# A change to a kernel

A Trainium2 kernel in Tile. Each change is traced through the code before it is run; then its result is given, and at the end why.

## The inputs

From the reference program:

~~~python
kernel_name = 'mk_gnn_preln_d1_gnn_r8_3109e3'
_drawn_inputs = setup_inputs
def setup_inputs(seed: int=0):
    np.random.seed(seed)
    _w = jnp.asarray
    def _rec_inputs():
        import jax
        import jax.numpy as jnp
        _gk = jax.random.key(seed)
        x = -0.0003713 + 1 * jax.random.normal(jax.random.fold_in(_gk, 1), (6250, 256), jnp.float32)
        _s = jax.random.randint(jax.random.fold_in(_gk, 2), (100000,), 0, 6250, jnp.int32)
        _d = jax.random.randint(jax.random.fold_in(_gk, 3), (100000,), 0, 6250, jnp.int32)
        _loop = jnp.arange(6250, dtype=jnp.int32)
        src = jnp.concatenate([_s, _d, _loop])
        dst = jnp.concatenate([_d, _s, _loop])
        _o = jnp.argsort(dst, stable=True)
        src = src[_o]
        dst = dst[_o]
        edge_attr_65 = 0.000166551 + 1.00014 * jax.random.normal(jax.random.fold_in(_gk, 11), (206250, 65), jnp.float32)
        return (x, src, dst, edge_attr_65)
    x, src, dst, edge_attr_65 = _rec_inputs()
    def _L0_gnn_setup():
        import jax, jax.numpy as jnp
        import numpy as np
        N_NODES = 6250
        N_EDGES = 100000
        D = 256
        F_EDGE = 64
        LN_EPS = 1e-05
        key = jax.random.key(seed)
        ks = jax.random.split(key, 12)
        s = 0.05
        return {'x': jax.random.normal(ks[0], (N_NODES, D), jnp.float32), 'edge_index': jax.random.randint(ks[1], (2, N_EDGES), 0, N_NODES, jnp.int64), 'edge_attr': jax.random.normal(ks[2], (N_EDGES, F_EDGE + 1), jnp.float32), 'W_e1': jax.random.normal(ks[3], (D, F_EDGE), jnp.float32) * s, 'b_e1': jnp.zeros((D,), jnp.float32), 'W_e2': jax.random.normal(ks[4], (D, D), jnp.float32) * s, 'b_e2': jnp.zeros((D,), jnp.float32), 'W_le': jax.random.normal(ks[5], (D, D), jnp.float32) * s, 'b_le': jnp.zeros((D,), jnp.float32), 'W_g1': jax.random.normal(ks[6], (D, D), jnp.float32) * s, 'b_g1': jnp.zeros((D,), jnp.float32), 'ln_g': jnp.ones((D,), jnp.float32), 'ln_b': jnp.zeros((D,), jnp.float32), 'W_g2': jax.random.normal(ks[7], (D, D), jnp.float32) * s, 'b_g2': jnp.zeros((D,), jnp.float32)}
    _L0_gnn_all = _L0_gnn_setup()
    _L0_gnn_in = {k: v for k, v in _L0_gnn_all.items() if k in ('W_e1', 'b_e1', 'W_e2', 'b_e2', 'W_le', 'b_le', 'W_g1', 'b_g1', 'ln_g', 'ln_b', 'W_g2', 'b_g2')}
    del _L0_gnn_all
    return {'x': x, 'src': src, 'dst': dst, 'edge_attr_65': edge_attr_65, 'L0_gnn_W_e1': _L0_gnn_in['W_e1'], 'L0_gnn_b_e1': _L0_gnn_in['b_e1'], 'L0_gnn_W_e2': _L0_gnn_in['W_e2'], 'L0_gnn_b_e2': _L0_gnn_in['b_e2'], 'L0_gnn_W_le': _L0_gnn_in['W_le'], 'L0_gnn_b_le': _L0_gnn_in['b_le'], 'L0_gnn_W_g1': _L0_gnn_in['W_g1'], 'L0_gnn_b_g1': _L0_gnn_in['b_g1'], 'L0_gnn_ln_g': _L0_gnn_in['ln_g'], 'L0_gnn_ln_b': _L0_gnn_in['ln_b'], 'L0_gnn_W_g2': _L0_gnn_in['W_g2'], 'L0_gnn_b_g2': _L0_gnn_in['b_g2']}
def setup_inputs(seed=0):
    import zlib
    import numpy as np
    out = dict(_drawn_inputs(seed))
    spreads = {'L0_gnn_b_e1': (0.0, 2.0),
     'L0_gnn_b_e2': (0.0, 0.445),
     'L0_gnn_b_le': (0.0, 0.1),
     'L0_gnn_b_g1': (0.0, 2.0),
     'L0_gnn_ln_g': (1.0, 0.2),
     'L0_gnn_ln_b': (0.0, 0.1),
     'L0_gnn_b_g2': (0.0, 0.1)}
    factors = {'edge_attr_65': 4.079, 'L0_gnn_W_e1': 4.893}
    for name, (base, spread) in spreads.items():
        noise = np.random.default_rng([zlib.crc32(name.encode()), seed]).standard_normal(out[name].shape)
        drawn = base * np.exp(spread * noise) if base else spread * noise
        out[name] = jnp.asarray(drawn.astype(out[name].dtype))
    for name, factor in factors.items():
        out[name] = (out[name] * factor).astype(out[name].dtype)
    return out
~~~

## The kernel

This version passes the check below. Parts that the changes do not touch are left out, as marked.

~~~python
from collections import deque
from contextlib import ExitStack
import concourse.bass as bass
import concourse.tile as tile
from concourse import mybir
from concourse.masks import make_identity, make_lower_triangular
from concourse._compat import with_exitstack
F32 = mybir.dt.float32
I32 = mybir.dt.int32
AF = mybir.ActivationFunctionType
ALU = mybir.AluOpType
AX = mybir.AxisListType
PSUM = bass.MemoryType.PSUM
DRAM = bass.MemoryType.DRAM
P = 128
N = 6250
D = 256
F = 64
E = 206250
EPS = 1e-5
NW = -(-N // P)
S = 4
L = 6
W = 32
GE = S * L * P
NF = E // GE
NB = NF * L + 1
NT = NB * S
NG = NF + 1
NP = -(-NB // 2)
MARGIN = 768
DEG = E // N
LEAD = 22
LEAST = 1
SHRINK = 36
HG = 16
FEW = 6
QUIET = (0, 1)
TURN = 1
CH = 4
AHEAD = 10
assert DEG * N == E and NF * GE + S * P >= E
def group_of(b):
    return b // L
def blocks_of(g):
    return range(g * L, min((g + 1) * L, NB))
def windows_of(g):
    lo = (GE * g - MARGIN) // DEG
    hi = (GE * (g + 1) + MARGIN) // DEG
    return [w for w in range(NW) if w * P <= hi and (w + 1) * P > lo]
def groups_of(w):
    return [g for g in range(NG) if w in windows_of(g)]
def chunks():
    t = 0
    while t < NW:
        n = min(CH, N // P - t)
        if n <= 0:
            yield t, N - t * P, 1
            return
        yield t, P, n
        t += n
def spread_out(p):
    m = p - p % 16
    return [(a, b) for a, b in ((0, m), (m, p)) if a < b]
def rows(ap, t, p, n):
    return ap[t * P:t * P + p * n, :].rearrange("(t p) d -> p t d", p=p)
@with_exitstack
def gnn_kernel(ctx: ExitStack, tc: tile.TileContext, x, src_c, dst_c, dst_r, pol_c, raw_t, w_e1t, w_e2,
               w_let, w_g1t, w_g2t, vec_c, row_v, x_t, out):
    nc = tc.nc
    const = ctx.enter_context(tc.tile_pool(name="const", bufs=1))
    dram = ctx.enter_context(tc.tile_pool(name="dram", bufs=1, space=DRAM))
    hb_d = dram.tile([N, D], F32, name="hb_d")
    st_d = dram.tile([NW, 2, P], F32, name="st_d")
    def load(name, shape, src, eng):
        t = const.tile(shape, src.dtype, name=name)
        eng.dma_start(out=t, in_=src)
        return t
    def vec(w_t):
        return w_t.rearrange("(c p) n -> p c n", p=P)
    ident = const.tile([P, P], F32, name="ident")
    eps_t = const.tile([P, 1], F32, name="eps_t")
    zero_c = const.tile([P, 1], F32, name="zero_c")
    we1_s = const.tile([P, D], F32, name="we1_s")
    wc_s = const.tile([P, 2, D], F32, name="wc_s")
    bc_s = const.tile([P, 2, D], F32, name="bc_s")
    src_s = const.tile([P, NT], I32, name="src_s")
    pol_s = const.tile([P, NT], F32, name="pol_s")
    rel = const.tile([P, NT], F32, name="rel")
    base_b = const.tile([P, NG, S], F32, name="base_b")
    rowid = const.tile([P, NG], F32, name="rowid")
    rs_s = const.tile([P, NW], F32, name="rs_s")
    nm_s = const.tile([P, NW], F32, name="nm_s")
    iota_w = const.tile([P, W], F32, name="iota_w")
    iota_p = const.tile([P, P], F32, name="iota_p")
    mid = const.tile([P, NG], F32, name="mid")
    ones = const.tile([P, P], F32, name="ones")
    bad_i = const.tile([1, 1], I32, name="bad_i")
    def row_stats(pool, p, t, row_of, mv=None):
        if mv is None:
            mv = pool.tile([P, t, 2], F32, name=f"mv{t}")
        for i in range(t):
            st = pool.tile([P, 6], F32, name="st")
            nc.vector.bn_stats(st[:p], row_of(i))
            nc.vector.bn_aggr(mv[:p, i, :], st[:p])
        return mv
    def one_over_std(rs, mv, p):
        nc.scalar.activation(rs, mv[:p, :, 1], AF.Sqrt, bias=eps_t[:p])
        nc.vector.reciprocal(rs, rs)
    def finish_nodes(nd, ps, w, n):
        r = w * P
        def turn(a):
            pt = ps()
            for c in range(2):
                nc.tensor.transpose(pt[:, 0, c * P:c * P + n], a[:n, c * P:(c + 1) * P], ident[:n, :n])
            aT = nd.tile([P, 2, P], F32, name="aT")
            if n == P:
                nc.scalar.activation(aT, pt[:, 0, :].rearrange("p (c n) -> p c n", c=2), AF.Copy)
            else:
                for c in range(2):
                    nc.scalar.activation(aT[:, c, :n], pt[:, 0, c * P:c * P + n], AF.Copy)
            return aT
        def first(aT, bias_by_pe=False):
# ... lines 124 to 128 left out
            hs = nd.tile([P, D], F32, name="hs")
# ... lines 130 to 135 left out
            rs = nd.tile([P, 1], F32, name="rs1")
# ... lines 137 to 139 left out
        def second(hs):
            pt = ps()
            for c in range(2):
                nc.tensor.transpose(pt[:, 0, c * P:c * P + n], hs[:n, c * P:(c + 1) * P], ident[:n, :n])
            nT = nd.tile([P, 2, P], F32, name="nT")
            for c in range(2):
                nc.scalar.activation(nT[:, c, :n], pt[:, 0, c * P:c * P + n], AF.Relu, bias=lnb_s[:, c:c + 1],
                                     scale=lng_s[:, c:c + 1])
            return nT
        def third(nT, xt):
            po = ps()
            for c in range(2):
                nc.tensor.matmul(po[:n, 0, :], nT[:, c, :n], wg2_s[:, c, :], start=c == 0, stop=c == 1)
            ot = nd.tile([P, D], F32, name="ot")
            nc.vector.tensor_add(ot[:n], po[:n, 0, :], xt[:n])
            for i, (a, b) in enumerate(spread_out(n)):
                eng = nc.scalar if i else nc.sync
                eng.dma_start(out=out[bass.ds(r + a, b - a), :], in_=ot[a:b])
        def load_x():
            xt = nd.tile([P, D], F32, name="xt3")
            for a, b in spread_out(n):
                nc.sync.dma_start(out=xt[a:b], in_=x[bass.ds(r + a, b - a), :])
            return xt
        def offset(xt, c):
            h = slice(c * P, (c + 1) * P)
            nc.vector.scalar_tensor_tensor(xt[:n, h], xt[:n, h], zero_c[:n], bg2_b[:n, h], op0=ALU.add, op1=ALU.add)
        return turn, first, second, third, load_x, offset
    NU = 2 * NB
    fast = ExitStack()
    fast.enter_context(tc.manual_schedule())
    with fast:
        big = ExitStack()
        ld = big.enter_context(tc.tile_pool(name="ld", bufs=4))
        sel_p = big.enter_context(tc.tile_pool(name="sel", bufs=3))
        e1_p = big.enter_context(tc.tile_pool(name="e1", bufs=8))
        msg_p = big.enter_context(tc.tile_pool(name="msg", bufs=LEAD + 2))
        psz = big.enter_context(tc.tile_pool(name="psz", bufs=7, space=PSUM))
        psd = big.enter_context(tc.tile_pool(name="psd", bufs=1, space=PSUM))
        raw, sel, e1, hg, msg, ms = {}, {}, {}, {}, {}, {}
        pd = psd.tile([P, 2, D], F32, name="pd")
        def ps():
            return psz.tile([P, 2, D], F32, name="pz")
        def load_pair(q):
            if q < NP:
                raw[q] = ld.tile([P, 512], F32, name="raw")
                nc.sync.dma_start(out=raw[q], in_=raw_t[q])
        def first_layer(q):
            bs = [b for b in (2 * q, 2 * q + 1) if b < NB]
            if not bs:
                return
            for b in bs:
                e1[b] = e1_p.tile([P, 2, 512], F32, name="e1")
            pe = {}
            for c in range(2):
                for s, b in enumerate(bs):
                    pe[s, c] = ps().rearrange("p a b -> p (a b)")
                    nc.tensor.matmul(pe[s, c], we1_s[s * F:(s + 1) * F, c * P:(c + 1) * P],
                                     raw[q][s * F:(s + 1) * F, :], start=True, stop=True)
            for c in range(2):
                for s, b in enumerate(bs):
                    if s == c == 1:
                        nc.vector.tensor_scalar(e1[b][:, c, :], pe[s, c], be1_s[:, c:c + 1], 0.0, op0=ALU.add,
                                                op1=ALU.max)
                    else:
                        nc.scalar.activation(e1[b][:, c, :], pe[s, c], AF.Relu, bias=be1_s[:, c:c + 1])
            raw.pop(q)
        def plain(u):
            return u < LEAD and u % 3 == 1
        def edge_part(u):
            nonlocal last_z
            b, v = divmod(u, 2)
            pz = ps()
            for i in range(2):
                k = (2 * v + i) * P
                for c in range(2):
                    last_z = nc.tensor.matmul(pz[:, i, :], e1[b][:, c, k:k + P], wc_s[:, c, :], start=c == 0, stop=c == 1)
            msg[u] = msg_p.tile([P, 2, D], F32, name="msg")
            if plain(u):
                nc.scalar.activation(msg[u], pz, AF.Copy)
            else:
                nc.vector.tensor_add(msg[u], pz, bc_s)
            if v == 1:
                e1.pop(b)
        last_z = None
        sums = lambda last: None
        def by_two(q):
            return FEW <= q < NP - FEW
        def turn_of(q):
            if not by_two(q):
                if q + 2 < NP:
                    first_layer(q + 2)
                sums(q == NP - 1)
                load_pair(q + 4)
            elif q % 2 == 0:
                first_layer(q + 2)
                sums(False)
                first_layer(q + 3)
                load_pair(q + 4)
                load_pair(q + 5)
        def forward(u):
            edge_part(u)
            if u % 4 == TURN:
                turn_of(u // 4)
        nc.vector.memset(eps_t, EPS)
        nc.vector.memset(zero_c, 0.0)
        nc.vector.memset(ones, 1.0)
        nc.vector.memset(rs_s, 0.0)
        nc.vector.memset(nm_s, 0.0)
        for _ in range(9):
            nc.tensor.matmul(ps()[:, 0, :P], ones, ones, start=True, stop=True)
        make_identity(nc, ident)
        warm = const.tile([P, 1], F32, name="warm")
        nc.scalar.activation(warm, eps_t, AF.Sqrt, bias=eps_t)
        nc.scalar.dma_start(out=we1_s, in_=w_e1t)
        vecs = load("vecs", [P, 8], vec_c, nc.scalar)
        be1_s, be2_s, lng_s, lnb_s = (vecs[:, 2 * i:2 * i + 2] for i in range(4))
        load_pair(0)
        early = ExitStack()
        w0 = early.enter_context(tc.tile_pool(name="w0", bufs=1))
        wle_s = w0.tile([P, 2, D], F32, name="wle_s")
        nc.sync.dma_start(out=wle_s, in_=vec(w_let))
        we2_s = w0.tile([P, 2, D], F32, name="we2_s")
        nc.scalar.dma_start(out=we2_s, in_=vec(w_e2))
        nc.gpsimd.iota(iota_w, pattern=[[1, W]], base=0, channel_multiplier=0, allow_small_or_imprecise_dtypes=True)
        nc.gpsimd.iota(iota_p, pattern=[[1, P]], base=0, channel_multiplier=0, allow_small_or_imprecise_dtypes=True)
        nc.gpsimd.iota(mid, pattern=[[GE, NG]], base=GE // 2, channel_multiplier=0, allow_small_or_imprecise_dtypes=True)
        p32 = const.tile([P, 1], F32, name="p32")
        for j in range(S):
            nc.gpsimd.iota(p32[j * W:(j + 1) * W], pattern=[[0, 1]], base=0, channel_multiplier=1,
                           allow_small_or_imprecise_dtypes=True)
        full = NF * L * S
        dst_f = w0.tile([P, NT], F32, name="dst_f")
        be2_b = w0.tile([P, 2, P], F32, name="be2_b")
        with tc.tile_pool(name="p1", bufs=4) as p1, tc.tile_pool(name="p1x", bufs=11) as p1x:
            parts = list(chunks())
            xts, mvs = {}, {}
            units = iter(range(LEAD))
            def load_rows(k, halves=1):
                if k < len(parts):
                    t0, p, t = parts[k]
                    xts[k] = p1x.tile([P, CH, D], F32, name="xt")
                    h = t // halves
                    for i in range(halves):
                        for a, b in spread_out(p):
                            nc.sync.dma_start(out=xts[k][a:b, i * h:(i + 1) * h], in_=rows(x, t0 + i * h, p, h)[a:b])
            def stats(k, i0, i1):
                t0, p, t = parts[k]
                if i0 == 0:
                    mvs[k] = p1.tile([P, CH, 2], F32, name="mvx")
                for i in range(i0, min(i1, t)):
                    row_stats(p1, p, 1, lambda _: xts[k][:p, i, :], mvs[k][:, i:i + 1, :])
            def root(k):
                t0, p, t = parts[k]
                nc.scalar.activation(rs_s[:p, t0:t0 + t], mvs[k][:p, :t, 1], AF.Sqrt, bias=eps_t[:p])
            def nodes_out(k):
                t0, p, t = parts[k]
                rs, nm = rs_s[:p, t0:t0 + t], nm_s[:p, t0:t0 + t]
                nc.vector.reciprocal(rs, rs)
                nc.vector.scalar_tensor_tensor(nm, mvs[k][:p, :t, 0], -1.0, rs, op0=ALU.mult, op1=ALU.mult)
                xt = xts.pop(k)
                for i in range(t):
                    nc.scalar.activation(xt[:p, i, :], xt[:p, i, :], AF.Relu, bias=nm_s[:p, t0 + i:t0 + i + 1],
                                         scale=rs_s[:p, t0 + i:t0 + i + 1])
                hb = p1.tile([P, CH, D], F32, name="hb")
                for i in range(t):
                    nc.gpsimd.tensor_add(hb[:p, i, :], xt[:p, i, :], ble_b[:p])
                for a, b in spread_out(p):
                    nc.sync.dma_start(out=rows(hb_d, t0, p, t)[a:b], in_=hb[a:b, :t])
            def product():
                for k in range(2):
                    pw = ps()
                    for j in range(2):
                        nc.tensor.matmul(pw[:, 0, :], we2_s[:, j, k * P:(k + 1) * P], wle_s[:, j, :], start=j == 0,
                                         stop=j == 1)
                    if k:
                        nc.scalar.activation(wc_s[:, k, :], pw[:, 0, :], AF.Copy)
                    else:
                        nc.vector.tensor_copy(wc_s[:, k, :], pw[:, 0, :])
            def offset():
                pw = ps()
                for i in range(2):
                    for j in range(2):
                        nc.tensor.matmul(pw[:, i, :], be2_b[:, j, :], wle_s[:, j, :], start=j == 0, stop=j == 1)
                nc.scalar.activation(bc_s, pw, AF.Copy)
            load_pair(1)
            load_rows(0, 2)
            rows_b = const.tile([P, 3, D], F32, name="rows_b")
            nc.scalar.dma_start(out=rows_b, in_=row_v.rearrange("(o r) d -> o r d", o=1).to_broadcast([P, 3, D]))
            ble_b, bg1_b, bg2_b = (rows_b[:, i, :] for i in range(3))
            load_rows(1)
            load_rows(2)
# ... lines 331 to 335 left out
            for k in range(6, AHEAD):
                load_rows(k)
            first_layer(0)
            lists = {3: (src_s, src_c), 5: (pol_s, pol_c), 7: (dst_f.bitcast(I32), dst_c)}
            for k in range(len(parts) + 1):
                if k < len(parts):
                    stats(k, 0, 2)
                if k == 0:
                    for j in range(2):
                        nc.vector.tensor_copy(be2_b[:, j, :], be2_s[:, j:j + 1].to_broadcast([P, P]))
                    product()
                if k:
                    nodes_out(k - 1)
                    load_rows(k - 1 + AHEAD)
                if k < len(parts):
                    stats(k, 2, CH)
                    root(k)
                if k == 0:
                    first_layer(1)
                    offset()
                for _ in range((k > 0) + (k > 2 and k % 3 > 0)):
                    u = next(units, None)
                    if u is not None:
                        forward(u)
                if k in lists:
                    t, src = lists[k]
                    nc.scalar.dma_start(out=t, in_=src[:, :NT])
            nc.gpsimd.tensor_copy(dst_f, dst_f.bitcast(I32))
            for u in units:
                forward(u)
            nc.vector.tensor_scalar(pol_s, pol_s, 0.0, 1.0, op0=ALU.max, op1=ALU.min)
            nc.vector.tensor_scalar_add(pol_s, pol_s, 0.01)
        wg1_s = const.tile([P, 2, D], F32, name="wg1_s")
        wg2_s = const.tile([P, 2, D], F32, name="wg2_s")
        def node_weights():
            nc.sync.dma_start(out=wg1_s, in_=vec(w_g1t))
            nc.sync.dma_start(out=wg2_s, in_=vec(w_g2t))
        def first_rows():
            pb = ps().rearrange("p a b -> p (a b)")[:, :NG * S].rearrange("p (g j) -> p g j", j=S)
            nc.tensor.matmul(pb[:, :NF, :], ones[0:1, :],
                             dst_f[0:1, :full].rearrange("o (g r) -> o g r", r=L * S)[:, :, :S], start=True, stop=True)
            nc.tensor.matmul(pb[:, NF, :], ones[0:1, :], dst_f[0:1, full:], start=True, stop=True)
            nc.scalar.activation(base_b, pb, AF.Copy)
        def rows_of_edges():
            nc.vector.tensor_tensor(
                rel[:, :full].rearrange("p (g k j) -> p g k j", k=L, j=S),
                dst_f[:, :full].rearrange("p (g k j) -> p g k j", k=L, j=S),
                base_b[:, :NF, :].rearrange("p g (o j) -> p g o j", o=1).to_broadcast([P, NF, L, S]), ALU.subtract)
            nc.vector.tensor_tensor(rel[:, full:], dst_f[:, full:], base_b[:, NF, :], ALU.subtract)
        def stats_out():
            pt = ps()
            for i, t in enumerate((rs_s, nm_s)):
                nc.tensor.transpose(pt[:NW, i, :P], t, ident)
            st_s = w0.tile([NW, 2, P], F32, name="st_s")
            nc.scalar.activation(st_s, pt[:NW, :, :P], AF.Copy)
            nc.sync.dma_start(out=st_d, in_=st_s)
        def row_numbers():
            for j in range(S):
                q = slice(j * W, (j + 1) * W)
                nc.vector.tensor_scalar(rowid[q], base_b[q, :, j], p32[q], None, op0=ALU.add)
        far = w0.tile([P, 2, NG], F32, name="far")
        ends = w0.tile([P, 3], F32, name="ends")
        bad = w0.tile([P, 3], F32, name="bad")
        bad3 = w0.tile([3, 1], F32, name="bad3")
        def by_group(i, op):
            def step():
                nc.vector.tensor_reduce(far[:, i, :NF], dst_f[:, :full].rearrange("p (g r) -> p g r", r=L * S),
                                        axis=AX.X, op=op)
                nc.vector.tensor_reduce(far[:, i, NF:], dst_f[:, full:], axis=AX.X, op=op)
            return step
        def by_row(i, op):
            def step():
                nc.vector.tensor_reduce(ends[:, i:i + 1], rel, axis=AX.X, op=op)
            return step
        def verdict():
            nc.vector.scalar_tensor_tensor(far[:, 0, :], far[:, 0, :], float(DEG), mid, op0=ALU.mult, op1=ALU.subtract)
            nc.vector.scalar_tensor_tensor(far[:, 1, :], far[:, 1, :], -float(DEG), mid, op0=ALU.mult, op1=ALU.add)
            nc.vector.tensor_reduce(ends[:, 2:3], far.rearrange("p a b -> p (a b)"), axis=AX.X, op=ALU.max)
            nc.vector.tensor_scalar(bad[:, 0:1], ends[:, 0:1], float(W - 1), None, op0=ALU.is_gt)
            nc.vector.tensor_scalar(bad[:, 1:2], ends[:, 1:2], 0.0, None, op0=ALU.is_lt)
            nc.vector.tensor_scalar(bad[:, 2:3], ends[:, 2:3], float(GE // 2 + MARGIN), None, op0=ALU.is_gt)
        def count():
            pq = ps()
            nc.tensor.matmul(pq[:3, 0, 0:1], bad, ones[:, 0:1], start=True, stop=True)
            nc.vector.tensor_copy(bad3, pq[:3, 0, 0:1])
        def total():
            pq = ps()
            nc.tensor.matmul(pq[:1, 0, 0:1], bad3, ones[0:3, 0:1], start=True, stop=True)
            nc.vector.tensor_copy(bad_i, pq[:1, 0, 0:1])
        with tc.tile_pool(name="hg", bufs=HG) as hg_p, tc.tile_pool(name="ms", bufs=5) as ms_p, \
                tc.tile_pool(name="sel2", bufs=9) as sel2_p, tc.tile_pool(name="nd", bufs=3) as nd:
            got = 0
            acc = {}
            made = 0
            summed = 0
            def gathers(last, behind=None):
                nonlocal got
                while got < min(NU, last):
                    u = got
                    got += 1
                    hg[u] = hg_p.tile([P, 2, D], F32, name="hg")
                    for i in range(2):
                        g = nc.gpsimd.indirect_dma_start(
                            out=hg[u][:, i, :], out_offset=None, in_=hb_d,
                            in_offset=bass.IndirectOffsetOnAxis(ap=src_s[:, 2 * u + i:2 * u + i + 1], axis=0))
                        if behind is not None:
                            tc.add_manual_dep(g.ins, behind.ins.name, mybir.DependencyInfo(
                                mybir.DependencyClass.Sync, mybir.DependencyReason.DATA), reason="gathers in step with PE")
                            behind = None
            def select(g):
                return [(g, lambda k=k: rows_of_block(g, k)) for k in range(len(blocks_of(g)))]
            def rows_of_block(g, k):
                t = (g * L + k) * S
                if k == 0:
                    sel[g] = sel_p.tile([P, L * S, W], F32, name="sel")
                nc.vector.scalar_tensor_tensor(
                    sel[g][:, k * S:(k + 1) * S, :], iota_w.rearrange("p (o w) -> p o w", o=1).to_broadcast([P, S, W]),
                    zero_c, rel[:, t:t + S].rearrange("p (t o) -> p t o", o=1).to_broadcast([P, S, W]), op0=ALU.add,
                    op1=ALU.is_equal)
            def piece():
                if steps and steps[0][0] <= now:
                    steps.popleft()[1]()
                elif rest:
                    rest.popleft()[1]()
            def whole(u):
                m = msg.pop(u)
                if plain(u):
                    nc.vector.tensor_add(m, m, bc_s)
                for i in range(2):
                    nc.vector.scalar_tensor_tensor(hg[u][:, i, :], m[:, i, :], pol_s[:, 2 * u + i:2 * u + i + 1],
                                                   hg[u][:, i, :], op0=ALU.mult, op1=ALU.add)
                    if u == NU - 1:
                        nc.scalar.activation(hg[u][:, i, :], hg[u][:, i, :], AF.Relu)
                if u < NU - 1:
                    nc.scalar.activation(hg[u], hg[u], AF.Relu)
            def add_up(b):
                g = group_of(b)
                k = b - g * L
                if k == 0:
                    acc[g] = pd[:, g % 2, :] if g < NG - 1 else ps()[:, 0, :]
                    while rest and rest[0][0] <= g:
                        rest.popleft()[1]()
                for j in range(S):
                    m = hg[2 * b + j // 2]
                    nc.tensor.matmul(acc[g][j * W:(j + 1) * W, :], sel[g][:, k * S + j, :], m[:, j % 2, :],
                                     start=k == 0, stop=b == blocks_of(g)[-1])
                hg.pop(2 * b)
                hg.pop(2 * b + 1)
                return g if b == blocks_of(g)[-1] else None
            def keep(g):
                if g is not None:
                    ms[g] = ms_p.tile([P, D], F32, name="ms")
                    if g != NG - 2:
                        nc.scalar.activation(ms[g], acc.pop(g), AF.Copy)
                    else:
                        nc.vector.tensor_copy(ms[g], acc.pop(g))
                    sel.pop(g)
                    for w in range(NW):
                        if groups_of(w)[-1] == g:
                            late.pop(w)()
                        elif groups_of(w)[-1] == g + 1 < NG - 1:
                            late[w] = node_work(w)
            def add_pairs(last=False):
                nonlocal summed
                whole_groups = []
                while summed < NP and min(4 * summed + 4, NU) < made + last:
                    for b in (2 * summed, 2 * summed + 1):
                        if b < NB:
                            whole_groups.append(add_up(b))
                            if b % L == 0 and group_of(b) + 2 < NG:
                                rest.extend(select(group_of(b) + 2))
                    summed += 1
                for g in whole_groups:
                    keep(g)
# ... lines 510 to 514 left out
            ending = {-2: [], -1: []}
            def at(u, fn):
                todo.setdefault(max(u, now), deque()).append(fn)
            def node_work(w, spread_now=False):
# ... lines 519 to 523 left out
                def spread():
                    box["xt"] = load_x()
                    box["hT"] = nd.tile([P, 2, P], F32, name="hT")
                    nc.sync.dma_start(out=box["hT"][:, :, :n], in_=x_t[:, :, w * P:w * P + n])
                    st = nd.tile([P, 2, P], F32, name="stb")
# ... lines 529 to 531 left out
                    for g in gs:
                        s2 = sel2_p.tile([P, P], F32, name="s2")
# ... lines 534 to 538 left out
                def ready(i, c):
                    hT, st = box["hT"], box["st"]
                    nc.vector.scalar_tensor_tensor(hT[:, c, :n], hT[:, c, :n], zero_c, st[:, i, :n], op0=ALU.add,
                                                   op1=(ALU.mult, ALU.add)[i])
                def sums_of(part):
                    for c in range(2):
                        if part[0] == gs[0]:
                            box["pa", c] = ps()[:, 0, :n]
                        for g in part:
                            nc.tensor.matmul(box["pa", c], ms[g][:, c * P:(c + 1) * P],
                                             box["sel2"][gs.index(g)][:, :n], start=g == gs[0], stop=g == gs[-1])
                def halves_out():
                    hT = box["hT"]
                    for c in range(2):
                        nc.vector.scalar_tensor_tensor(hT[:, c, :n], hT[:, c, :n], 0.0, box["pa", c], op0=ALU.max,
                                                       op1=ALU.add)
                def rows_of():
                    hT = box["hT"]
                    pa = ps()
                    for c in range(2):
                        for i, g in enumerate(gs):
                            nc.tensor.matmul(pa[:, c, :n], ms[g][:, c * P:(c + 1) * P], box["sel2"][i][:, :n],
                                             start=i == 0, stop=i == len(gs) - 1)
                    nc.vector.scalar_tensor_tensor(hT[:, :, :n], hT[:, :, :n], 0.0, pa[:, :, :n], op0=ALU.max,
                                                   op1=ALU.add)
                    if gs[-1] < NG - 2:
                        at(now + far_apart[0], one)
                def one():
                    box["hs"] = first(box["hT"], gs[-1] >= NG - 2)
                    if gs[-1] < NG - 2:
                        at(now + far_apart[1], two)
                def two():
                    box["nT"] = second(box["hs"])
                    if gs[-1] < NG - 2:
                        at(now + far_apart[2], three)
                def three():
                    third(box["nT"], box["xt"])
                if spread_now:
                    spread()
                else:
                    at(now + 2, spread)
                if gs[-1] < NG - 2:
                    return lambda: at(now + 2, rows_of)
                ending[gs[-1] - NG].append((sums_of, halves_out, rows_of, one, two, three, gs))
                return lambda: None
            def due():
                fns = todo.pop(now, deque())
                if fns and not (by_two(now // 4) and now % 8 in QUIET):
                    fns.popleft()()
                if fns:
                    todo.setdefault(now + 1, deque()).extendleft(reversed(fns))
            gathers(HG)
            sums = add_pairs
            for i, fn in ((0, first_rows), (1, rows_of_edges), (3, lambda: rest.extend(select(0) + select(1))), (5, row_numbers), (6, stats_out),
                          (8, node_weights)):
                at(LEAD + i, fn)
            for i, fn in enumerate((by_group(0, ALU.max), by_group(1, ALU.min), by_row(0, ALU.max), by_row(1, ALU.min),
                                    verdict, count, total)):
                at(LEAD + 22 + 5 * i, fn)
            flag = None
            for u in range(LEAD, NU):
                now = u
                forward(u)
                if u >= NU - 24:
                    gathers(4 * summed + HG)
                elif by_two(u // 4):
                    k = (u - TURN) % 8
                    gathers(4 * summed + HG - 8 + (1, 2, 3, 4, 5, 6, 6, 7)[k], last_z)
                else:
                    gathers(4 * summed + HG - 4 + (u - TURN) % 4 + 1, last_z)
                piece()
                while made < u + 1 - max(LEAST, LEAD - u // SHRINK) - (by_two(u // 4) and (u + 1) % 8 == TURN):
                    whole(made)
                    made += 1
                due()
                if len(rest) > 6:
                    piece()
                if u == NU - 24:
                    for w in range(NW):
                        if groups_of(w)[-1] == NG - 1:
                            late[w] = node_work(w, True)
                if u == LEAD + 60:
                    flag = nc.values_load(bad_i[0:1, 0:1], min_val=0, max_val=3 * P)
            while todo:
                now = min(todo)
                for fn in todo.pop(now):
                    fn()
            while steps:
                steps.popleft()[1]()
            before, last = ending[-2], ending[-1]
            for sums_of, halves_out, rows_of, one, two, three, gs in before:
                rows_of()
            for sums_of, halves_out, rows_of, one, two, three, gs in last:
                sums_of(gs[:-1])
            while made < NU:
# ... lines 634 to 654 left out
def any_order(tc, dram, v):
    nc = tc.nc
    acc_d = dram.tile([N + P, D], F32, name="acc_d")
    hb_d, we1_s, wc_s, bc_s, be1_s, ident = (v[k] for k in ("hb_d", "we1_s", "wc_s", "bc_s", "be1_s", "ident"))
    x = v["x"]
    raw_t, src_c, dst_c, dst_r, pol_c = (v[k] for k in ("raw_t", "src_c", "dst_c", "dst_r", "pol_c"))
    T = 2 * S
    with tc.tile_pool(name="sc", bufs=1) as sc, tc.tile_pool(name="sk", bufs=2) as sk, \
            tc.tile_pool(name="sp1", bufs=1, space=PSUM) as sp1, tc.tile_pool(name="sp2", bufs=2, space=PSUM) as sp2:
        tri = sc.tile([P, P], F32, name="tri")
        make_lower_triangular(nc, tri, 1.0, diag=True)
        spare = sc.tile([P, 1], F32, name="spare")
        nc.gpsimd.iota(spare, pattern=[[0, 1]], base=N, channel_multiplier=1, allow_small_or_imprecise_dtypes=True)
        zero = sc.tile([P, D], F32, name="zero")
# ... lines 669 to 671 left out
        def start(w, n):
            xt = sk.tile([P, D], F32, name="x_a")
            nc.sync.dma_start(out=xt[:n], in_=x[bass.ds(w * P, n), :])
            mv = v["row_stats"](sk, n, 1, lambda i: xt[:n])
            rs = sk.tile([P, 1], F32, name="rs_a")
            v["one_over_std"](rs[:n], mv, n)
            nc.vector.tensor_scalar(xt[:n], xt[:n], mv[:n, 0, 0:1], rs[:n], op0=ALU.subtract, op1=ALU.mult)
            nc.scalar.activation(xt[:n], xt[:n], AF.Relu)
            nc.sync.dma_start(out=acc_d[bass.ds(w * P, n), :], in_=xt[:n])
# ... lines 681 to 683 left out
        with tc.For_i(0, NP, 1) as q:
            raw = sk.tile([P, 512], F32, name="raw_a")
            nc.sync.dma_start(out=raw, in_=raw_t[bass.ds(q, 1)].rearrange("o p n -> p (o n)"))
            src = sk.tile([P, T], I32, name="src_a")
            nc.sync.dma_start(out=src, in_=src_c[:, bass.ds(q * T, T)])
            pol = sk.tile([P, T], F32, name="pol_a")
# ... lines 690 to 692 left out
            dst_i = sk.tile([P, T], I32, name="dst_a")
            nc.sync.dma_start(out=dst_i, in_=dst_c[:, bass.ds(q * T, T)])
            dst = sk.tile([P, T], F32, name="dstf_a")
            nc.vector.tensor_copy(dst, dst_i)
            dms = sk.tile([P, T], F32, name="dms_a")
            nc.vector.tensor_scalar(dms, dst, spare, None, op0=ALU.subtract)
            row_i = sk.tile([P, T * P], I32, name="row_a")
            nc.sync.dma_start(out=row_i, in_=dst_r[bass.ds(q, 1), :].to_broadcast([P, T * P]))
            row = sk.tile([P, T * P], F32, name="rowf_a")
            nc.vector.tensor_copy(row, row_i)
            e1 = sk.tile([P, 2, 2, 512], F32, name="e1_a")
            for s in range(2):
                for c in range(2):
                    pe = sp1.tile([P, 512], F32, name="pe_a")
# ... lines 707 to 709 left out
            for t in range(T):
                s, k = divmod(t, S)
                hg = sk.tile([P, D], F32, name="hg_a")
                nc.gpsimd.indirect_dma_start(out=hg, out_offset=None, in_=hb_d,
                                             in_offset=bass.IndirectOffsetOnAxis(ap=src[:, t:t + 1], axis=0))
                same = sk.tile([P, P], F32, name="same_a")
                cnt = sk.tile([P, 1], F32, name="cnt_a")
                nc.vector.scalar_tensor_tensor(same, row[:, t * P:(t + 1) * P], dst[:, t:t + 1], tri,
                                               op0=ALU.is_equal, op1=ALU.mult, accum_out=cnt)
                to = sk.tile([P, 1], F32, name="to_a")
                nc.vector.scalar_tensor_tensor(to, cnt, 1.0, dms[:, t:t + 1], op0=ALU.is_equal, op1=ALU.mult)
                idx = sk.tile([P, 1], I32, name="idx_a")
                nc.vector.tensor_scalar(idx, to, spare, None, op0=ALU.add)
                pz = sp2.tile([P, D], F32, name="pz_a")
                for c in range(2):
                    nc.tensor.matmul(pz, e1[:, s, c, k * P:(k + 1) * P], wc_s[:, c, :], start=c == 0, stop=c == 1)
                z = sk.tile([P, D], F32, name="z_a")
# ... lines 727 to 729 left out
                pd = sp2.tile([P, D], F32, name="pd_a")
                nc.tensor.matmul(pd, same, z, start=True, stop=True)
                m = sk.tile([P, D], F32, name="m_a")
# ... lines 733 to 735 left out
        def nodes(w, n):
            ac = sk.tile([P, D], F32, name="ac_a")
            nc.sync.dma_start(out=ac[:n], in_=acc_d[bass.ds(w * P, n), :])
            turn, one, two, three, load_x, offset = v["finish_nodes"](sk, lambda: sp1.tile([P, 1, D], F32, name="ps_a"), w, n)
            xt = load_x()
            offset(xt, 0)
            offset(xt, 1)
            three(two(one(turn(ac))), xt)
# ... lines 744 to 746 left out
def kernel(x, src, dst, edge_attr_65, L0_gnn_W_e1, L0_gnn_b_e1, L0_gnn_W_e2, L0_gnn_b_e2, L0_gnn_W_le, L0_gnn_b_le,
# ... lines 748 to 751 left out
    def laid(a):
        return np.ascontiguousarray(np.asarray(a))
    def padded(a, n, fill):
        a = np.asarray(a)
        p = np.full((n,) + a.shape[1:], fill, a.dtype)
        p[:a.shape[0]] = a
        return p
    def tiles(a, fill):
        a = padded(a, NT * P, fill)
        a = a.reshape((NT, P) + a.shape[1:])
        o = np.empty_like(a)
        n = NF * L * S
        o[:n] = np.swapaxes(a[:n].reshape((NF, S, L) + a.shape[1:]), 1, 2).reshape(o[:n].shape)
        o[n:] = a[n:]
        return o
    def cols(v):
        return laid(np.asarray(v).reshape(2, P).T)
    def edge_cols(a, fill):
        return laid(padded(tiles(a, fill), NP * 2 * S, fill).T)
    attr = np.asarray(edge_attr_65)
    raw = padded(tiles(attr[:, 1:], 0), NP * 2 * S, 0).reshape(NP, 2, S * P, F)
    ins = {
        "x": laid(x),
        "src_c": edge_cols(src, 0),
        "dst_c": edge_cols(dst, N),
        "dst_r": padded(tiles(dst, N), NP * 2 * S, N).reshape(NP, 2 * S * P),
        "pol_c": edge_cols(attr[:, 0], 0),
        "raw_t": laid(raw.transpose(0, 1, 3, 2)).reshape(NP, P, S * P),
        "w_e1t": laid(np.tile(np.asarray(L0_gnn_W_e1).T, (2, 1))),
        "w_e2": laid(L0_gnn_W_e2),
# ... lines 782 to 785 left out
        "row_v": laid(np.stack([np.asarray(v) for v in (L0_gnn_b_le, L0_gnn_b_g1, L0_gnn_b_g2)])),
        "x_t": laid(np.asarray(x).T.reshape(2, P, N).transpose(1, 0, 2)),
    }
    nc = bacc.Bacc("TRN2", target_bir_lowering=False, num_devices=1)
    arrays = {f"in_{k}_dram": a for k, a in ins.items()}
    args = [nc.dram_tensor(k, a.shape, mybir.dt.from_np(a.dtype), kind="ExternalInput").ap()
            for k, a in arrays.items()]
    args.append(nc.dram_tensor("out_0_dram", (N, D), F32, kind="ExternalOutput").ap())
    with tile.TileContext(nc) as tc:
        gnn_kernel(tc, *args)
    r = run_bass_kernel_spmd(nc, [arrays], core_ids=[0])
    return r.results[0]["out_0_dram"]
~~~

## The check

Each version is built for the chip and then run in the instruction-level simulator with its race detector on. The run must end, and the outputs must be finite and agree with the reference within bounds. A version can fail by a data race, a semaphore race, a deadlock, NaN or inf, wrong values, a read of memory that it has not written, or a refusal by the build. The simulator fills memory that was never written with NaN and refuses most reads of bytes that still belong to an earlier tile. Tile gives a tile its slot at its first write; tiles of one tag take their slots in the order in which the code first writes them, while other ready work may be reordered; a deadlock over slots is found when the kernel is built. The race detector takes semaphore waits and drains, with what follows from them, as order. Queue order serves between TensorE's matmuls and transposes, except in the row-tile case below; on another engine it does not order a compute instruction's write after an earlier compute instruction's read, whatever the distance. It also counts as data races, when nothing orders them, two engines on one PSUM bank and 32-partition quadrant, reads included; two matmuls from different row tiles of one tiling mode into one bank and quadrant; and two Pool instructions in which different Q7 cores both read or both write the same 16 partitions, the cores being counted from each operand's start partition. A wait on an engine's compute instruction covers its earlier compute instructions. Most reads of SBUF or PSUM bytes last written under another tensor's name are refused, padding included.

## Change 1, to the kernel above

~~~diff
--- before.py
+++ after.py
@@ -32,8 +32,12 @@
 DEG = E // N
 LEAD = 22
 LEAST = 1
-SHRINK = 36
-HG = 16
+EDGE, LAYER, SUMS, NODES = 1.754, 0.9, 0.46, 0.65
+STEP = 1.288
+AFLOAT = 6.0
+SHRINK = 44
+RAW = 4
+HG = 16 + RAW
 FEW = 6
 QUIET = (0, 1)
 TURN = 1
@@ -173,6 +177,7 @@
         sel_p = big.enter_context(tc.tile_pool(name="sel", bufs=3))
         e1_p = big.enter_context(tc.tile_pool(name="e1", bufs=8))
         msg_p = big.enter_context(tc.tile_pool(name="msg", bufs=LEAD + 2))
+        hx_p = big.enter_context(tc.tile_pool(name="hx", bufs=RAW))
         psz = big.enter_context(tc.tile_pool(name="psz", bufs=7, space=PSUM))
         psd = big.enter_context(tc.tile_pool(name="psd", bufs=1, space=PSUM))
         raw, sel, e1, hg, msg, ms = {}, {}, {}, {}, {}, {}
@@ -193,8 +198,9 @@
             for c in range(2):
                 for s, b in enumerate(bs):
                     pe[s, c] = ps().rearrange("p a b -> p (a b)")
-                    nc.tensor.matmul(pe[s, c], we1_s[s * F:(s + 1) * F, c * P:(c + 1) * P],
-                                     raw[q][s * F:(s + 1) * F, :], start=True, stop=True)
+                    z = nc.tensor.matmul(pe[s, c], we1_s[s * F:(s + 1) * F, c * P:(c + 1) * P],
+                                         raw[q][s * F:(s + 1) * F, :], start=True, stop=True)
+                paced(LAYER, z)
             for c in range(2):
                 for s, b in enumerate(bs):
                     if s == c == 1:
@@ -220,8 +226,10 @@
                 nc.vector.tensor_add(msg[u], pz, bc_s)
             if v == 1:
                 e1.pop(b)
+            paced(EDGE, last_z)
         last_z = None
         sums = lambda last: None
+        paced = lambda us, behind: None
         def by_two(q):
             return FEW <= q < NP - FEW
         def turn_of(q):
@@ -231,8 +239,8 @@
                 sums(q == NP - 1)
                 load_pair(q + 4)
             elif q % 2 == 0:
+                sums(False)
                 first_layer(q + 2)
-                sums(False)
                 first_layer(q + 3)
                 load_pair(q + 4)
                 load_pair(q + 5)
@@ -253,6 +261,11 @@
         nc.scalar.dma_start(out=we1_s, in_=w_e1t)
         vecs = load("vecs", [P, 8], vec_c, nc.scalar)
         be1_s, be2_s, lng_s, lnb_s = (vecs[:, 2 * i:2 * i + 2] for i in range(4))
+        src_0 = const.tile([P, 2 * RAW], I32, name="src_0")
+        mv_0 = const.tile([P, 2 * RAW, 2], F32, name="mv_0")
+        rs_0 = const.tile([P, 2 * RAW], F32, name="rs_0")
+        nm_0 = const.tile([P, 2 * RAW], F32, name="nm_0")
+        nc.scalar.dma_start(out=src_0, in_=src_c[:, :2 * RAW])
         load_pair(0)
         early = ExitStack()
         w0 = early.enter_context(tc.tile_pool(name="w0", bufs=1))
@@ -267,6 +280,12 @@
         for j in range(S):
             nc.gpsimd.iota(p32[j * W:(j + 1) * W], pattern=[[0, 1]], base=0, channel_multiplier=1,
                            allow_small_or_imprecise_dtypes=True)
+        for u in range(RAW):
+            hg[u] = hx_p.tile([P, 2, D], F32, name="hg")
+            for i in range(2):
+                nc.gpsimd.indirect_dma_start(
+                    out=hg[u][:, i, :], out_offset=None, in_=x,
+                    in_offset=bass.IndirectOffsetOnAxis(ap=src_0[:, 2 * u + i:2 * u + i + 1], axis=0))
         full = NF * L * S
         dst_f = w0.tile([P, NT], F32, name="dst_f")
         be2_b = w0.tile([P, 2, P], F32, name="be2_b")
@@ -336,19 +355,25 @@
             for k in range(6, AHEAD):
                 load_rows(k)
             first_layer(0)
-            lists = {3: (src_s, src_c), 5: (pol_s, pol_c), 7: (dst_f.bitcast(I32), dst_c)}
+            lists = {3: (src_s, src_c), 9: (dst_f.bitcast(I32), dst_c), 11: (pol_s, pol_c)}
             for k in range(len(parts) + 1):
-                if k < len(parts):
+                last = len(parts) - 1
+                if k < last - 1:
                     stats(k, 0, 2)
+                if k == last:
+                    stats(k, 0, CH)
+                    root(k)
                 if k == 0:
                     for j in range(2):
                         nc.vector.tensor_copy(be2_b[:, j, :], be2_s[:, j:j + 1].to_broadcast([P, P]))
                     product()
-                if k:
+                if 0 < k <= last:
                     nodes_out(k - 1)
                     load_rows(k - 1 + AHEAD)
-                if k < len(parts):
-                    stats(k, 2, CH)
+                if k == last:
+                    nodes_out(k)
+                if k < last:
+                    stats(k, 2 if k < last - 1 else 0, CH)
                     root(k)
                 if k == 0:
                     first_layer(1)
@@ -361,8 +386,18 @@
                     t, src = lists[k]
                     nc.scalar.dma_start(out=t, in_=src[:, :NT])
             nc.gpsimd.tensor_copy(dst_f, dst_f.bitcast(I32))
-            for u in units:
+            for n, u in enumerate(units):
+                for m in range(n * RAW // 2, (n + 1) * RAW // 2):
+                    row_stats(w0, P, 2, lambda i: hg[m][:, i, :], mv_0[:, 2 * m:2 * m + 2, :])
                 forward(u)
+            nc.scalar.activation(rs_0, mv_0[:, :, 1], AF.Sqrt, bias=eps_t)
+            nc.vector.reciprocal(rs_0, rs_0)
+            nc.vector.scalar_tensor_tensor(nm_0, mv_0[:, :, 0], -1.0, rs_0, op0=ALU.mult, op1=ALU.mult)
+            for u in range(RAW):
+                for i in range(2):
+                    k = 2 * u + i
+                    nc.scalar.activation(hg[u][:, i, :], hg[u][:, i, :], AF.Relu, bias=nm_0[:, k:k + 1],
+                                         scale=rs_0[:, k:k + 1])
             nc.vector.tensor_scalar(pol_s, pol_s, 0.0, 1.0, op0=ALU.max, op1=ALU.min)
             nc.vector.tensor_scalar_add(pol_s, pol_s, 0.01)
         wg1_s = const.tile([P, 2, D], F32, name="wg1_s")
@@ -422,26 +457,34 @@
             pq = ps()
             nc.tensor.matmul(pq[:1, 0, 0:1], bad3, ones[0:3, 0:1], start=True, stop=True)
             nc.vector.tensor_copy(bad_i, pq[:1, 0, 0:1])
-        with tc.tile_pool(name="hg", bufs=HG) as hg_p, tc.tile_pool(name="ms", bufs=5) as ms_p, \
+        with tc.tile_pool(name="hg", bufs=HG - RAW) as hg_p, tc.tile_pool(name="ms", bufs=5) as ms_p, \
                 tc.tile_pool(name="sel2", bufs=9) as sel2_p, tc.tile_pool(name="nd", bufs=3) as nd:
-            got = 0
+            got = 2 * RAW
             acc = {}
             made = 0
             summed = 0
-            def gathers(last, behind=None):
+            spent = 0.0
+            def gather(behind=None):
                 nonlocal got
-                while got < min(NU, last):
-                    u = got
-                    got += 1
-                    hg[u] = hg_p.tile([P, 2, D], F32, name="hg")
-                    for i in range(2):
-                        g = nc.gpsimd.indirect_dma_start(
-                            out=hg[u][:, i, :], out_offset=None, in_=hb_d,
-                            in_offset=bass.IndirectOffsetOnAxis(ap=src_s[:, 2 * u + i:2 * u + i + 1], axis=0))
-                        if behind is not None:
-                            tc.add_manual_dep(g.ins, behind.ins.name, mybir.DependencyInfo(
-                                mybir.DependencyClass.Sync, mybir.DependencyReason.DATA), reason="gathers in step with PE")
-                            behind = None
+                u, i = divmod(got, 2)
+                got += 1
+                if i == 0:
+                    hg[u] = (hx_p if u % HG < RAW else hg_p).tile([P, 2, D], F32, name="hg")
+                g = nc.gpsimd.indirect_dma_start(
+                    out=hg[u][:, i, :], out_offset=None, in_=hb_d,
+                    in_offset=bass.IndirectOffsetOnAxis(ap=src_s[:, 2 * u + i:2 * u + i + 1], axis=0))
+                if behind is not None:
+                    tc.add_manual_dep(g.ins, behind.ins.name, mybir.DependencyInfo(
+                        mybir.DependencyClass.Sync, mybir.DependencyReason.DATA), reason="gathers in step with PE")
+            def gathers(last):
+                while got < 2 * min(NU, last):
+                    gather()
+            def in_step(us, behind):
+                nonlocal spent
+                spent += us
+                while (got - 2 * RAW) * STEP < spent + AFLOAT and got < 2 * min(NU, 4 * summed + HG):
+                    gather(behind)
+                    behind = None
             def select(g):
                 return [(g, lambda k=k: rows_of_block(g, k)) for k in range(len(blocks_of(g)))]
             def rows_of_block(g, k):
@@ -459,6 +502,8 @@
                     rest.popleft()[1]()
             def whole(u):
                 m = msg.pop(u)
+                if u < RAW:
+                    nc.vector.tensor_add(hg[u], hg[u], ble_b.rearrange("p (o d) -> p o d", o=1).to_broadcast([P, 2, D]))
                 if plain(u):
                     nc.vector.tensor_add(m, m, bc_s)
                 for i in range(2):
@@ -477,10 +522,11 @@
                         rest.popleft()[1]()
                 for j in range(S):
                     m = hg[2 * b + j // 2]
-                    nc.tensor.matmul(acc[g][j * W:(j + 1) * W, :], sel[g][:, k * S + j, :], m[:, j % 2, :],
-                                     start=k == 0, stop=b == blocks_of(g)[-1])
+                    z = nc.tensor.matmul(acc[g][j * W:(j + 1) * W, :], sel[g][:, k * S + j, :], m[:, j % 2, :],
+                                         start=k == 0, stop=b == blocks_of(g)[-1])
                 hg.pop(2 * b)
                 hg.pop(2 * b + 1)
+                paced(SUMS, z)
                 return g if b == blocks_of(g)[-1] else None
             def keep(g):
                 if g is not None:
@@ -582,14 +628,20 @@
                 ending[gs[-1] - NG].append((sums_of, halves_out, rows_of, one, two, three, gs))
                 return lambda: None
             def due():
+                nonlocal spent
                 fns = todo.pop(now, deque())
                 if fns and not (by_two(now // 4) and now % 8 in QUIET):
+                    spent += NODES
                     fns.popleft()()
                 if fns:
                     todo.setdefault(now + 1, deque()).extendleft(reversed(fns))
-            gathers(HG)
+            gathers(RAW + 1)
             sums = add_pairs
-            for i, fn in ((0, first_rows), (1, rows_of_edges), (3, lambda: rest.extend(select(0) + select(1))), (5, row_numbers), (6, stats_out),
+            paced = in_step
+            def strips():
+                rows_of_edges()
+                rest.extend(select(0) + select(1))
+            for i, fn in ((0, first_rows), (1, strips), (5, row_numbers), (6, stats_out),
                           (8, node_weights)):
                 at(LEAD + i, fn)
             for i, fn in enumerate((by_group(0, ALU.max), by_group(1, ALU.min), by_row(0, ALU.max), by_row(1, ALU.min),
@@ -601,13 +653,11 @@
                 forward(u)
                 if u >= NU - 24:
                     gathers(4 * summed + HG)
-                elif by_two(u // 4):
-                    k = (u - TURN) % 8
-                    gathers(4 * summed + HG - 8 + (1, 2, 3, 4, 5, 6, 6, 7)[k], last_z)
-                else:
-                    gathers(4 * summed + HG - 4 + (u - TURN) % 4 + 1, last_z)
                 piece()
-                while made < u + 1 - max(LEAST, LEAD - u // SHRINK) - (by_two(u // 4) and (u + 1) % 8 == TURN):
+                lag = max(LEAST, LEAD - RAW - u // SHRINK) + (by_two(u // 4) and (u + 1) % 8 == TURN)
+                ready_for = min(u + 1 - lag, 5 * (u + 1 - LEAD) // 4)
+                while made < ready_for:
+                    gathers(made + 1)
                     whole(made)
                     made += 1
                 due()
@@ -786,7 +836,7 @@
         "row_v": laid(np.stack([np.asarray(v) for v in (L0_gnn_b_le, L0_gnn_b_g1, L0_gnn_b_g2)])),
         "x_t": laid(np.asarray(x).T.reshape(2, P, N).transpose(1, 0, 2)),
     }
-    nc = bacc.Bacc("TRN2", target_bir_lowering=False, num_devices=1)
+    nc = bacc.Bacc("TRN2", target_bir_lowering=False, num_devices=1, dynamic_dma_scratch_size=8192)
     arrays = {f"in_{k}_dram": a for k, a in ins.items()}
     args = [nc.dram_tensor(k, a.shape, mybir.dt.from_np(a.dtype), kind="ExternalInput").ap()
             for k, a in arrays.items()]
~~~

### Trace

**Step 1. Hunks in order.**
- Constants: pacing figures, SHRINK 44, RAW 4, HG 20.
- Pool `hx`: 4 slots of 2 KiB.
- `first_layer` and `edge_part` call `paced`, a no-op at first.
- In by-two turns `sums(False)` moves ahead of the first `first_layer`.
- `src_0`, `mv_0`, `rs_0`, `nm_0`: const tiles. Eight early gathers from `x` go into `hx`.
- The statistics loop is reordered, and the `dst_f` and `pol_s` loads come later.
- The last early units get `row_stats` for the raw tiles, then a normalising Relu in place.
- `gather`, `gathers`, `in_step` work in half units; the hg pool has 16 slots.
- `whole` adds `ble_b` for u < 4; `add_up` and `due` feed the pacing.
- `strips` merges two steps; a new `made` rule follows; the DMA scratch becomes 8192.

**Step 2. Sizes.** NW=49, GE=3072, NF=67, NB=403, NT=1612, NG=68, NP=202, NU=806. `chunks()` gives 12 parts of four windows and one of 106 rows, so 13 parts.

**Step 3. Is every part still normalised once?** `last`=12. For k=0..10, `stats(k,0,2)` then `stats(k,2,CH)`. At k=11 the second call starts at 0, so `mvs[11]` is made there. At k=12, `stats(12,0,CH)` and `root(12)` come before `nodes_out(11)` and `nodes_out(12)`. `nodes_out(k-1)` for k=1..12 covers 0..11. Each part has its root before its reciprocal, and `xts` pops match. At k=13 only units are forwarded. All hb_d rows are written.

**Step 4. Do the statistics cover all four raw units?** Units taken in the loop, k=1..13: 1,1,1,2,2,1,2,2,1,2,2,1,2 = 20. Two remain, n=0 and 1: `range(0,2)` and `range(2,4)`. All of m=0..3 are done, filling `mv_0` columns 0..7 before `rs_0` reads them. The lambda using `m` is called at once, so late binding does no harm.

**Step 5. Are the values equal to those of hb_d?** hb is relu((x-mean)·rstd) + ble. Here the row of `x` is gathered by `src_0`, the same first eight columns of `src_c`; the Relu uses `nm_0` and `rs_0`; `whole` adds `ble_b` before the polarity product. Those are the same terms. `got = 2 * RAW` starts hb_d gathers at unit 4. Both `src_0` and `x` are written before the gather reads them.

**Step 6. Slots.** Units with u%20 < 4 use hx, the rest hg: 24 takes the slot of 4, 20 that of 0. `in_step` is bounded by `4 * summed + HG`, so unit u is gathered only when the matmuls on u-20 are already in the code. `gathers(made + 1)` has no such bound. Can it overrun? After a sum, made ≤ 4·summed+4. At most eight steps pass before the next, gaining at most about 10, so made stays near 4·summed+14, below 20. First sums: at u=25 made is 3, none; at u=33 made after u=32 is min(33-19, 55//4)=13, giving summed=3. Safe. A half gather left open is completed by `2 * min(NU, made+1)`.

**Step 7. Do messages overrun?** msg has 24 slots. At u=22, units 0..22 live: 23. Then ready_for is 1, 2, 3, 5 for u=22..25, so live never exceeds 23, and later the lag is at most 19.

**Step 8. Can the manual dependency close a cycle?** Each gather waits on `z` or `last_z`, a matmul already emitted. In this phase the printed Pool work is gathers and the load of `bad_i` at u=82; PE waits on Vector, which waits on earlier gathers. Every edge points back in the code. No cycle.

**Step 9. Moved `sums`.** Group ends fall on the second block of a pair (L=6), so `keep` follows the whole group. The `pd` halves share a bank, but Tile orders the copy and the next group's matmul, both on one tile. `first_layer` takes PSUM slots in program order and `e1` does not depend on the move.

**Step 10. Is `bad_i` still written before `values_load` at u=82?** The checks are queued at 44, 49, 54, 59, 64, 69, 74; slots with u%8 in 0,1 are skipped. Groups now end at about u=33, 49, 57, 73, 81. Window 0 ends with group 1 and window 1 with group 2, so their node steps queue from 51 and 59. Slots 50..79 hold 24 steps. Known steps are six checks, eight node steps, a spread per window, and whatever the left-out part of `spread` queues. That part and `far_apart` are not printed, so the margin is not exact. Deferred steps go first, so `total` should run by u=82, and `due()` precedes the load in that trip.

**Step 11. `strips`.** It runs at u=23, after `first_rows` at 22; neither is a skipped slot, as q=5 is not by_two. `rel` is written before any `rows_of_block`. Group 0 is summed at u=33, and `while rest` flushes what is missing. `dst_f` is converted before these.

**Step 12. The tail.** At u=805 `sums(True)` with made=804 brings summed to 201; `gathers(824)` reaches all 806. Later `in_step` calls find nothing left.

**Step 13. Space in bytes.** Const 35808 with the new 160; ld, sel, e1, msg, hx 107520; w0 13280 with `st` 32; hg 32768, ms 5120, sel2 4608; nd about 18720 from the printed names. The total is 217824. With 8192 of scratch instead of 16384, about 216 KiB is available; the Trainium skill gives 224 KiB active and 16 KiB for the usual carveout. Net growth is 192 against about 3.3 KiB left; hidden tiles could use some. It closes on the printed names.

**Step 14. The smaller descriptor ring.** The Trainium skill says too many descriptors for the carveout can hang. One gather has 128 rows of 1 KiB, a few KiB of descriptors spread over the ring's 16 partitions, so one fits. What the ring does when many are queued is not stated by the skill; this stays a residual risk.

**Step 15. Same-engine order and legality.** `st` in w0 has one slot, written and read by Vector repeatedly; Tile's release depends on all accessors, as for the four-slot `st` of p1 that is also reused. The Relu in place on hg follows `bn_stats` across engines, and Tile tracks that tile. `ble_b` broadcast to [P,2,D] is a Vector operand from SBUF. No Pool operand touches PSUM.

**Step 16. Weighing.** No certain fault was found. The riskiest new access is the rewrite of hx slots by units 20..23, closed by `got < 2 * min(NU, 4 * summed + HG)`. Next come the timing of `total` and the scratch size. A pass is forecast.

Verdict before the run: it passes the check (chance of passing: 82 in 100).

### Result

The version passed the check. It also gave the right result on a Trainium2 chip.

## Why change 1 passed

A near version was refused by the build:

~~~text
ValueError: Not enough space for pool "p1x" with 44 kb per partition, max_allocated=0 in MemoryType.SB. There was 42.84375 kb per partition left
  Pool allocated at kernel.py:276
  line 798, in kernel: gnn_kernel(tc, *args)
~~~

From that version to this one (the hunks that bear on the fault; 10 others are left out):

~~~diff
--- before.py
+++ after.py
@@ -33,6 +33,10 @@
 LEAD = 22
 LEAST = 1
-SHRINK = 36
-HG = 16
+EDGE, LAYER, SUMS, NODES = 1.754, 0.9, 0.46, 0.65
+STEP = 1.288
+AFLOAT = 6.0
+SHRINK = 44
+RAW = 4
+HG = 16 + RAW
 FEW = 6
 QUIET = (0, 1)
@@ -174,7 +178,5 @@
         e1_p = big.enter_context(tc.tile_pool(name="e1", bufs=8))
         msg_p = big.enter_context(tc.tile_pool(name="msg", bufs=LEAD + 2))
-        xp = big.enter_context(tc.tile_pool(name="xp", bufs=2))
-        for _ in range(2):
-            nc.vector.memset(xp.tile([P, 2, D], F32, name="xpt"), 0.0)
+        hx_p = big.enter_context(tc.tile_pool(name="hx", bufs=RAW))
         psz = big.enter_context(tc.tile_pool(name="psz", bufs=7, space=PSUM))
         psd = big.enter_context(tc.tile_pool(name="psd", bufs=1, space=PSUM))
@@ -257,4 +262,9 @@
         vecs = load("vecs", [P, 8], vec_c, nc.scalar)
         be1_s, be2_s, lng_s, lnb_s = (vecs[:, 2 * i:2 * i + 2] for i in range(4))
+        src_0 = const.tile([P, 2 * RAW], I32, name="src_0")
+        mv_0 = const.tile([P, 2 * RAW, 2], F32, name="mv_0")
+        rs_0 = const.tile([P, 2 * RAW], F32, name="rs_0")
+        nm_0 = const.tile([P, 2 * RAW], F32, name="nm_0")
+        nc.scalar.dma_start(out=src_0, in_=src_c[:, :2 * RAW])
         load_pair(0)
         early = ExitStack()
@@ -365,6 +387,16 @@
                     nc.scalar.dma_start(out=t, in_=src[:, :NT])
             nc.gpsimd.tensor_copy(dst_f, dst_f.bitcast(I32))
-            for u in units:
+            for n, u in enumerate(units):
+                for m in range(n * RAW // 2, (n + 1) * RAW // 2):
+                    row_stats(w0, P, 2, lambda i: hg[m][:, i, :], mv_0[:, 2 * m:2 * m + 2, :])
                 forward(u)
+            nc.scalar.activation(rs_0, mv_0[:, :, 1], AF.Sqrt, bias=eps_t)
+            nc.vector.reciprocal(rs_0, rs_0)
+            nc.vector.scalar_tensor_tensor(nm_0, mv_0[:, :, 0], -1.0, rs_0, op0=ALU.mult, op1=ALU.mult)
+            for u in range(RAW):
+                for i in range(2):
+                    k = 2 * u + i
+                    nc.scalar.activation(hg[u][:, i, :], hg[u][:, i, :], AF.Relu, bias=nm_0[:, k:k + 1],
+                                         scale=rs_0[:, k:k + 1])
             nc.vector.tensor_scalar(pol_s, pol_s, 0.0, 1.0, op0=ALU.max, op1=ALU.min)
             nc.vector.tensor_scalar_add(pol_s, pol_s, 0.01)
@@ -790,5 +837,5 @@
         "x_t": laid(np.asarray(x).T.reshape(2, P, N).transpose(1, 0, 2)),
     }
-    nc = bacc.Bacc("TRN2", target_bir_lowering=False, num_devices=1)
+    nc = bacc.Bacc("TRN2", target_bir_lowering=False, num_devices=1, dynamic_dma_scratch_size=8192)
     arrays = {f"in_{k}_dram": a for k, a in ins.items()}
     args = [nc.dram_tensor(k, a.shape, mybir.dt.from_np(a.dtype), kind="ExternalInput").ap()
~~~

By the printed names the tightest place is SBUF while `p1x` is open. It takes 11 slots of 4096 bytes, 45056 in all, and every `big` pool, `hx` included, is already open by then.

The near version's message reports 42.84375 KiB left, that is 43872 bytes: 1184 too few. That version held `xp`, two 2 KiB slots (4096 bytes), and had the default scratch.

This version drops `xp` and adds `hx_p` at `bufs=RAW`, 4 x 2048 = 8192 bytes. It also adds 160 bytes of const tiles and 32 for `st` in `w0`. Alone that would leave 43872 + 4096 - 8384 = 39584, and the same refusal would be likely (not run). `dynamic_dma_scratch_size=8192` halves the 16 KiB per partition that the Trainium skill gives for descriptor scratch. With 8192 bytes back, 47776 are left against 45056, a spare of 2720. That pools must fit comes from the message; the sizes come from the code.

The other risk, reuse of `hx` and `hg` slots, is held by `got < 2 * min(NU, 4 * summed + HG)`: unit u is gathered in step only after unit u - 20 has been summed in the code. The direct calls `gathers(made + 1)` stay inside the same distance. The message does not test this; the pass does.

The trace in hindsight. Step 13 decided the space question, but on the wrong phase. "The total is 217824" counts the `hg` phase; with `p1` (16640) and `p1x` (45056) open the same printed names give 156608 + 61696 = 218304, so about 2,700 bytes remain by names and 2720 by the message, less than "about 3.3 KiB left".

Step 9 is false at the end: "Group ends fall on the second block of a pair" fails for the last group, whose only block, 402, is the first of pair 201. No harm follows. Step 8's "Each gather waits on `z` or `last_z`" is too wide: `in_step` sets `behind = None` after its first gather, and the direct `gathers` calls pass no dependency; the conclusion that no cycle closes is unaffected.

The other recounted figures hold. Step 10 rested partly on the left-out `spread` and `far_apart`; the pass settles that timing. Step 14's ring doubt is settled by the reported right result on the chip.

To carry over. When a change adds a pool opened early, add up SBUF at every phase in which later pools are open, here `p1x` as well as `hg`, and count what a smaller `dynamic_dma_scratch_size` gives back.
